# A change to a kernel

A Trainium2 kernel in raw Bass. Each change is traced through the code before it is run; then its result is given, and at the end why.

## The inputs

From the reference program:

~~~python
kernel_name = 'mk_gnn_resnorm_d4_gnn_r8_10d1a4'
~~~

The reference program's inputs, by name, type and shape:

~~~text
x: float32 [1250, 512]
src: int32 [21250]
dst: int32 [21250]
edge_attr_512: float32 [21250, 512]
L0_gnn_W1: float32 [512, 512]
L0_gnn_b1: float32 [512]
L0_gnn_W2: float32 [512, 512]
L0_gnn_b2: float32 [512]
L1_gnn_W1: float32 [512, 256]
L1_gnn_b1: float32 [256]
L1_gnn_W2: float32 [256, 512]
L1_gnn_b2: float32 [512]
L2_gnn_W: float32 [512, 512]
L2_gnn_b: float32 [512]
L3_gnn_W1: float32 [512, 512]
L3_gnn_b1: float32 [512]
L3_gnn_W2: float32 [512, 512]
L3_gnn_b2: float32 [512]
L3_gnn_gamma: float32 [512]
L3_gnn_beta: float32 [512]
~~~

## The kernel

This version passes the check below. Parts that the changes do not touch are left out, as marked.

~~~python
from contextlib import ExitStack
import concourse.bass as bass
from concourse import mybir
F32 = mybir.dt.float32
F32R = mybir.dt.float32r
BF16 = mybir.dt.bfloat16
F16 = mybir.dt.float16
I32 = mybir.dt.int32
ALU = mybir.AluOpType
ACT = mybir.ActivationFunctionType
AX = mybir.AxisListType
P = 128
N = 1250
D = 512
DH = 256
E = 21250
KC = D // P
NT = (N + P - 1) // P
TAIL = N - (NT - 1) * P
TPG = 4
GE = P * TPG
NG = (E + GE - 1) // GE
LAST = E - (NG - 1) * GE
LAST_P, LAST_R = divmod(LAST - P * 2, 2)
W = 38
NCODE = NT * W
CH = 418
CS = CH - 2
NCH = 3
CUTS = [(0, CH), (CH, 2 * CS + 2), (2 * CS + 2, N)]
BLOCK_SPAN = 7
BE = 256
NB = GE // BE
EW = 32
RING = 9
RING_C = 3
HOTS = 4
XRING = 3
ROWS_A = 32
Z_POOL, Z_DVE, Z_ACT = 2, 4, 8
FLAG_AT = 33
ACT_LOS = (2, 1, 2, 1)
NPAIR = NG // 2
LATE = 9
TURN_X = (18, 23)
GROUP_CUTS = (8, 16, 22, 28, 34, 38, NG)
GNODES, SLACK = 30, 24
NODE_CUTS = [0] + [GNODES * g - SLACK for g in GROUP_CUTS[:-1]] + [N]
NCUT = len(NODE_CUTS) - 1
SOON = 16
CMAX = max(b - a for a, b in zip(NODE_CUTS, NODE_CUTS[1:]))
XTILES = 4
TLAG = 3
BN_PARTS = ((0, 2 * P), (2 * P, 6 * P), (6 * P, N))
LN_SETS = ((0, 2), (2, 4), (4, 6), (6, 8), (8, 9), (9, 10))
PE_SUMS = (2, 3, 5, 6, 8, 9)
EPS = 1e-5
assert LAST_P == 1 and LAST_R == 0 and CS * (NCH - 1) + CH == N and NCODE <= 512 and NG == 2 + NT * HOTS and NG % 2 == 0 and NB * EW * 2 == P and not any(g % 2 for g in GROUP_CUTS)
assert BLOCK_SPAN * GE + 1 <= 4096 and BE < LAST < GE and (TPG * 2 + 3) * NG <= 512
def rows(j):
    return P if j < NT - 1 else TAIL
def gnn_kernel(nc, x, src, dst, edge_attr, w01, b01, w02, b02, w11, b11, w12, b12, w2, b2,
               w31, b31, w32, b32, gamma, beta, out, x3_dram):
    with ExitStack() as ctx:
        cursor = [(nc.sbuf_base + 31) // 32 * 32]
        def place(nbytes):
            at = cursor[0]
            cursor[0] += (nbytes + 31) // 32 * 32
            return at
        def at(name, shape, dtype, offset):
            return nc.alloc_sbuf_tensor_at(name, shape, dtype, offset=offset)
        def sb(name, shape, dtype):
            size = 2 if dtype in (BF16, F16) else 4
            n = 1
            for s in shape[1:]:
                n *= s
            return at(name, shape, dtype, place(n * size))
        def sem(name):
            return ctx.enter_context(nc.semaphore(name))
# ... lines 80 to 87 left out
        w2_s = sb("w2_s", [P, KC, D], F32)
        w01_s, w02_s = (at(n, [P, KC, D], F32, r_w + i * KC * D * 4) for i, n in enumerate(("w01_s", "w02_s")))
        w31_s, w32_s = (at(n, [P, KC, D], F32, r_w + i * KC * D * 4) for i, n in enumerate(("w31_s", "w32_s")))
        counts = at("counts", [P, NT, N], F32R, r_c)
        countsT = at("countsT", [P, NT, N], F32R, r_a)
        counts_x = at("counts_x", [P, NT, N], F32, r_c)
        countsT_x = at("countsT_x", [P, NT, N], F32, r_a)
        def f32(ap):
            return ap if ap.dtype == F32 else ap.bitcast(F32)
        def diagonal_of(c):
            main = c[:, :, :].rearrange("p j n -> p (j n)")[:, 0:(NT - 1) * (N + P)].rearrange("p (j r) -> p j r", r=N + P)[:, :, 0:P]
            return main, c[:, NT - 1, (NT - 1) * P:N]
        xT0 = at("xT0", [P, KC, N], F32, r_z)
        u_hi = at("u_hi", [P, NT, D], F32R, r_h)
# ... lines 102 to 148 left out
        def ea_slot(i):
            early = z2_lo_at // (TPG * D * 4)
            if early <= i < early + RING_C:
                return at(f"ea{i}", [P, TPG, D], F32, r_c + (XRING + i - early) * TPG * D * 4)
            return at(f"ea{i}", [P, TPG, D], F32, r_a + (i if i < early else i - RING_C) * TPG * D * 4)
# ... lines 154 to 162 left out
        cols = sb("cols", [P, 5, KC], F32)
# ... lines 164 to 169 left out
        hot_w = at("hot_w", [P, RING, TPG, EW], F32, w11_at)
        assert RING * TPG * EW <= 3 * D and w11_at + 4 * D * 4 <= w2_at
        zn = at("zn", [P, 2, D], F32, w2_at)
        h1 = at("h1", [P, KC, CMAX], F32, w2_at + 2 * D * 4)
        assert 2 * D + KC * CMAX <= KC * D
        base_i = sb("base_i", [1, 1 + NB, NG], I32)
# ... lines 176 to 190 left out
        degt = sb("degt", [P, 4, NT], F32)
        bn_st = sb("bn_st", [P, KC, NCUT, 6], F32)
        bn_mv = sb("bn_mv", [P, KC, 2], F32)
        bn_t = sb("bn_t", [P, 4, KC], F32)
        assert cursor[0] <= nc.sbuf_usable_end, cursor[0] - nc.sbuf_usable_end
        ps = ctx.enter_context(nc.psum_tensor("ps", [P, 8, 512], F32))
# ... lines 197 to 226 left out
        x3_copied = sem("x3_copied")
        pre_done, h1_ready, h2_done = sem("pre_done"), sem("h1_ready"), sem("h2_done")
        ea_loaded = [sem(f"ea_loaded{i}") for i in range(RING)]
        xg_loaded = [[sem(f"xg_loaded{i}_{r}") for r in range(TPG)] for i in range(XRING)]
# ... lines 231 to 237 left out
        w02_split, w2_split = sem("w02_split"), sem("w2_split")
        h1_hi0_ready, h1_f0_ready, z2_hi_ready = sem("h1_hi0_ready"), sem("h1_f0_ready"), sem("z2_hi_ready")
        h2_ready, bn_step, bn_sq, bn_ready = (
            sem("h2_ready"), sem("bn_step"), sem("bn_sq"), sem("bn_ready"))
        bn_calc, mv3_set = sem("bn_calc"), sem("mv3_set")
        std3_ready, rstd3_ready, nmr3_ready = sem("std3_ready"), sem("rstd3_ready"), sem("nmr3_ready")
        hn_dve, hn_act = sem("hn_dve"), sem("hn_act")
        def last_sum(j):
            return ps[0:rows(j), (j + 4) % 8, :] if j in PE_SUMS else xn[0:rows(j), j, :]
        out_stored = sem("out_stored")
        def node_rows(t):
            return t[0:(NT - 1) * P, :].rearrange("(j p) d -> p j d", p=P)
        def w_view(t):
            return t.rearrange("(k p) n -> p k n", p=P)
        def feature_cols(t):
            return t.rearrange("(c p) -> p c", p=P)
        def ea_rows(g):
            return edge_attr[g * GE:(g + 1) * GE, :].rearrange("(b p r) d -> p b (r d)", b=NB, r=2)
        def at_chunk(q):
            return GROUP_CUTS[q] + (1 if NCUT - 3 <= q < NCUT - 1 else 3)
        def pair_at(m):
            return 2 * m + (3 if m >= SOON else 4)
        def chunk_of(j):
            return (j * P + rows(j) - 1) // CS if j < NT - 1 else NCH - 1
        def act_lo(g):
            return range(TPG - ACT_LOS[g % HOTS], TPG)
        def tile_rows(g, r):
            return LAST_P if g == NG - 1 and r >= 2 else P
        def halves(i):
            return 2 * i, 2 * i + 1
        def chunk_ready(q):
            return 2 * GROUP_CUTS[q]
        def load_rows(queue, name, t):
            for a, b in ((0, ROWS_A), (ROWS_A, NG - 1)):
                queue.dma_start(row[name][a:b, :], t[a * GE:b * GE].rearrange("(g e) -> g e", e=GE)).then_inc(rows_loaded[name], 16)
            queue.dma_start(row[name][NG - 1:NG, 0:LAST], t[(NG - 1) * GE:E].rearrange("(a e) -> a e", a=1)).then_inc(rows_loaded[name], 16)
        block = ctx.enter_context(nc.Block())
        @block.sync
        def _(sp):
# ... lines 277 to 282 left out
            sp.dma_start(xn[0:TAIL, NT - 1, :], x[(NT - 1) * P:N, :]).then_inc(x_loaded[3], 16)
            sp.dma_start(cols[:, 0, :], feature_cols(b01), allow_slow_non_contiguous=True).then_inc(cols_loaded, 16)
            sp.dma_start(w02_s[:, :, :], w_view(w02)).then_inc(w02_loaded, 16)
            for t, b in ((b02_b, b02), (b11_b, b11), (b12_b, b12), (b2_b, b2)):
# ... lines 287 to 289 left out
            sp.dma_start(w2_s[:, :, :], w_view(w2)).then_inc(w2_loaded, 16)
            for i, b in enumerate((b31, b32, gamma, beta)):
                sp.dma_start(cols[:, 1 + i, :], feature_cols(b), allow_slow_non_contiguous=True).then_inc(cols_loaded, 16)
            sp.wait_ge(g_ready, NT)
            sp.dma_start(w31_s[:, :, :], w_view(w31)).then_inc(w3_loaded, 16)
            sp.dma_start(w32_s[:, :, :], w_view(w32)).then_inc(w3_loaded, 16)
            sp.wait_ge(agg_done[2], NCH * KC)
            def load(g):
                s = g % RING
                if g >= RING:
                    sp.wait_ge(scat_done, g - RING + 1)
                if g < NG - 1:
                    sp.dma_start(ea[s][:, :, :].rearrange("p (b r) d -> p b (r d)", b=NB), ea_rows(g)).then_inc(ea_loaded[s], 16)
                    return
                e0 = g * GE
                sp.dma_start(ea[s][:, 0:2, :].rearrange("p r d -> p (r d)"),
                             edge_attr[e0:e0 + BE, :].rearrange("(p r) d -> p (r d)", r=2)).then_inc(ea_loaded[s], 16)
                sp.dma_start(ea[s][0:LAST_P, 2:4, :].rearrange("p r d -> p (r d)"),
                             edge_attr[e0 + BE:e0 + BE + 2 * LAST_P, :].rearrange("(p r) d -> p (r d)", r=2)).then_inc(ea_loaded[s], 16)
# ... lines 309 to 342 left out
            def lo_hots(g):
                slot = g % HOTS
                if g >= HOTS:
                    pool.wait_ge(cnt_done, g - HOTS + 1)
                for r in range(act_lo(g)[0]):
                    ins = pool.tensor_scalar(hot_lo[:, slot, r, :], iota_n[:, 0:P], src_loT[:, r, g:g + 1], None, ALU.is_equal)
                ins.then_inc(lo_ready, 1)
# ... lines 350 to 376 left out
                def fix_load(g, r, attrs):
                    n = g * TPG + r
                    pool.tensor_copy(idx4[:, 0, 0:1], srcT_i[:, r:r + 1, bass.ds(g, 1)].rearrange("p a b -> p (a b)")).then_inc(fix_idx, 1)
                    pool.wait_ge(fix_idx, n + 1)
                    pool.sem_inc(idx_seen, 1)
                    pool.indirect_dma_start(out=xg[:, 0, 0, :], out_offset=None, in_=x3_dram[:, :],
                                            in_offset=bass.IndirectOffsetOnAxis(ap=idx4[:, 0, 0:1], axis=0)).then_inc(fix_x, 16)
                    pool.dma_start(xg[0:attrs.shape[0], 1, 0, :], attrs).then_inc(fix_e, 16)
                    pool.wait_ge(fix_added, n * KC + KC + 1)
# ... lines 386 to 393 left out
            def gather(g):
                slot = g % XRING
                for r in range(TPG if g < NG - 1 else 2):
                    if g >= XRING:
                        pool.wait_ge(add_done, TPG * (g - XRING) + r + 1)
                    pool.indirect_dma_start(out=xg[:, slot, r, :], out_offset=None, in_=x3_dram[:, :],
                                            in_offset=bass.IndirectOffsetOnAxis(ap=srcT_i[:, r, g:g + 1], axis=0)).then_inc(xg_loaded[slot][r], 16)
# ... lines 401 to 403 left out
        def _(act):
            def evac_T(n, j, dst_t):
                act.wait_ge(xT_done, n + 1)
                act.copy(dst_t[:, :, P * j:P * j + rows(j)],
                         ps[:, n % 2, :].rearrange("p (c n) -> p c n", c=KC)[:, :, 0:rows(j)]).then_inc(xT_evac, 1)
# ... lines 409 to 422 left out
            def act_hots(g):
                slot = g % HOTS
                if g >= HOTS:
                    act.wait_ge(cnt_done, g - HOTS + 1)
                for i, r in enumerate(act_lo(g)):
                    act.activation(hot_abs[:, slot, i, :], iota_n[:, 0:P], ACT.Abs, bias=src_loT[:, r, g:g + 1], scale=-1.0).then_inc(abs_ready, 1)
                for i, r in enumerate(act_lo(g)):
                    abs_made[0] += 1
                    act.wait_ge(abs_ready, abs_made[0])
                    ins = act.activation(hot_lo[:, slot, r, :], hot_abs[:, slot, i, :], ACT.Relu, bias=one_s[:, 0:1], scale=-1.0)
                ins.then_inc(act_lo_ready, 1)
            def evac_u(j):
                act.wait_ge(u_done, j + 1)
                act.copy(u_hi[0:rows(j), j, :], ps[0:rows(j), 2 + j % 2, :])
                act.copy(u_f[0:rows(j), j, :], ps[0:rows(j), 2 + j % 2, :]).then_inc(u_evac, 1)
# ... lines 438 to 448 left out
            def evac_agg(layer, nc_, emit):
                with act.Fori(0, NCH) as i:
                    for cc in range(nc_):
                        act.wait_ge(agg_done[layer], i * nc_ + cc + 1)
                        emit(cc, bass.ds(i * CS, CH))
# ... lines 454 to 461 left out
            def sqrt_var(n):
                act.wait_ge(ln_step, 2 * n + 2)
                act.activation(std[:, n % 2:n % 2 + 1], mv[:, n % 2, 1:2], ACT.Sqrt, bias=eps_s[:, 0:1]).then_inc(std_ready, 1)
            def copy_x1(j):
                act.wait_ge(xT_done, NT + j + 1)
                if j >= XTILES:
                    act.wait_ge(g_done, j - XTILES + 1)
                act.copy(x1_hi[:, j % XTILES, :, 0:rows(j)],
                         ps[:, 4 + j % 2, :].rearrange("p (c n) -> p c n", c=KC)[:, :, 0:rows(j)]).then_inc(x1_hi_ready, 1)
            def norm_and_turn(cT):
                for j in range(NT - 1):
                    sqrt_var(j)
                for t in range(3 * NT):
                    j, q = divmod(t, 3)
                    act.wait_ge(t_done, t + 1)
                    n0, n1 = 4 * P * q, min(4 * P * (q + 1), N)
                    act.copy(cT[0:rows(j), j, n0:n1], ps[0:rows(j), t % 4, 0:n1 - n0]).then_inc(t_evac, 1)
                    if t == 2:
                        sqrt_var(NT - 1)
                    if t in TURN_X:
                        copy_x1(TURN_X.index(t))
# ... lines 483 to 488 left out
            def relu_g(j):
                act.wait_ge(g_read, j + 1)
                act.activation(g_hi[0:rows(j), j, :], g_f[0:rows(j), j % 4, :], ACT.Relu)
                act.activation(g_f[0:rows(j), j % 4, :], g_f[0:rows(j), j % 4, :], ACT.Relu).then_inc(g_relu, 1)
            for j in range(len(TURN_X), NT):
                copy_x1(j)
# ... lines 495 to 504 left out
            def scale_x(j):
                act.wait_ge(x_ready, NT + j + 1)
                if j >= 2:
                    act.wait_ge(xs_ready, j - 1)
                if j == 0:
                    act.wait_ge(deg_ready, 1)
                act.activation(xs_f[0:rows(j), j % 2, :], xn[0:rows(j), j, :], ACT.Copy, scale=deg[0:rows(j), 1, j:j + 1])
                act.activation(xs_hi[0:rows(j), j, :], xn[0:rows(j), j, :], ACT.Copy, scale=deg[0:rows(j), 1, j:j + 1]).then_inc(xs_done, 1)
# ... lines 513 to 529 left out
            act.copy(hT[:, :, :], x3T[:, :, :]).then_inc(x3_copied, 1)
            def rectify(g):
                s = g % RING
                act.wait_ge(add_done, TPG * g + TPG)
                if g < NG - 1:
                    act.activation(ea[s][:, :, :], ea[s][:, :, :], ACT.Relu).then_inc(relu_done, 1)
                    return
                act.activation(ea[s][:, 0:2, :], ea[s][:, 0:2, :], ACT.Relu)
                act.activation(ea[s][0:LAST_P, 2:4, :], ea[s][0:LAST_P, 2:4, :], ACT.Relu).then_inc(relu_done, 1)
            def evac_pair(m):
                act.wait_ge(scat_done, 2 * m + 2)
                if m >= 2:
                    act.wait_ge(turn_done, m - 1)
                act.copy(zn[:, m % 2, :], ps[:, 4 + m % 2, :]).then_inc(zn_ready, 1)
            def hidden_chunk(q, f):
                n = NODE_CUTS[q + 1] - NODE_CUTS[q]
                act.wait_ge(pre_done, q * KC + f + 1)
                if q and f == 0:
                    act.wait_ge(h2_done, q * KC)
                act.activation(h1[:, f, 0:n], ps[:, 2 + f % 2, 0:n], ACT.Relu, bias=cols[:, 1, f:f + 1]).then_inc(h1_ready, 1)
            for g in range(NG + LATE):
                if g < NG:
                    rectify(g)
                if g % 2 == 0 and 2 <= g <= NG:
                    evac_pair(g // 2 - 1)
                for q in range(NCUT):
                    if g in (at_chunk(q) + 1, at_chunk(q) + 2):
                        for f in halves(g - at_chunk(q) - 1):
                            hidden_chunk(q, f)
            act.wait_ge(bn_step, 2 * KC)
            act.activation(bn_t[:, 0, :], bn_mv[:, :, 1:2].rearrange("p c a -> p (c a)"), ACT.Sqrt, bias=eps_s[:, 0:1]).then_inc(bn_sq, 1)
            act.wait_ge(bn_ready, 1)
            for n0, n1 in BN_PARTS:
                for cc in range(KC // 2, KC):
                    ins = act.activation(hT[:, cc, n0:n1], hT[:, cc, n0:n1], ACT.Identity, bias=bn_t[:, 3, cc:cc + 1], scale=bn_t[:, 2, cc:cc + 1])
                ins.then_inc(hn_act, 1)
            def normalise(i):
                act.wait_ge(nmr3_ready, i + 1)
                for j in range(*LN_SETS[i]):
                    act.activation(xn[0:rows(j), j, :], last_sum(j), ACT.Identity, bias=nmr3[0:rows(j), j:j + 1],
                                   scale=rstd3[0:rows(j), j:j + 1]).then_inc(x_ready, 1)
            for i, (a, b) in enumerate(LN_SETS):
                act.wait_ge(ln_step, 2 * (3 * NT + b))
                act.activation(std3[:, a:b], mv3[:, a:b, 1:2].rearrange("p j a -> p (j a)"), ACT.Sqrt, bias=eps_s[:, 0:1]).then_inc(std3_ready, 1)
                if i:
                    normalise(i - 1)
            normalise(len(LN_SETS) - 1)
        @block.vector
        def _(dve):
            steps = [0]
            def step(ins):
                steps[0] += 1
                ins.then_inc(prep, 1)
                dve.wait_ge(prep, steps[0])
            dve.memset(row["dst_i"][ROWS_A:NG, BE:GE], -1).then_inc(row_pad, 1)
            dve.memset(row["src_i"][ROWS_A:NG, BE:GE], 0).then_inc(row_pad, 1)
# ... lines 586 to 599 left out
            srcT = tabT[:, TPG:2 * TPG, :]
            step(dve.tensor_scalar(hiT_i[:, :, :], srcT_i[:, :, :], P.bit_length() - 1, None, ALU.logical_shift_right))
            dve.scalar_tensor_tensor(out=src_loT[:, :, :], in0=hiT_i[:, :, :], scalar=float(-P), in1=srcT,
                                     op0=ALU.mult, op1=ALU.add).then_inc(idx_ready, 1)
# ... lines 604 to 610 left out
            def counts_check(i):
                if i == 0:
                    dve.tensor_scalar(ltT[:, :, :], codeT[:, :, :], 1.0, None, ALU.is_ge).then_inc(checked, 1)
                if i == 1:
                    dve.wait_ge(checked, 1)
# ... lines 616 to 626 left out
                if i == 5:
                    dve.wait_ge(checked, 4)
                    dve.tensor_scalar(flag3[:, 2:3], flag3[:, 1:2], float(E), None, ALU.is_lt).then_inc(checked, 1)
                if i == 6:
                    dve.wait_ge(checked, 5)
# ... lines 632 to 636 left out
            def edge_windows():
                valid = valid_w[:, :, :]
                step(dve.tensor_tensor(relwT[:, :, :].rearrange("p (b r) g -> p b r g", b=NB), dstT.rearrange("p (b r) g -> p b r g", b=NB),
                                       base2_b.unsqueeze(2).to_broadcast([P, NB, 2, NG]), ALU.subtract))
                step(dve.tensor_scalar(valid, relwT[:, :, :], 0.0, None, ALU.is_ge))
                step(dve.scalar_tensor_tensor(out=valid, in0=relwT[:, :, :], scalar=float(EW), in1=valid, op0=ALU.is_lt, op1=ALU.mult))
                dve.tensor_reduce(bad_col[:, 1:2], valid.rearrange("p t g -> p (t g)"), AX.X, ALU.add).then_inc(bad_ready, 1)
            def order_check():
                lo_b, hi_b = (tabT[0:1, 2 * TPG + i, :] for i in (1, 2))
                cut1 = NG + NG - 1
                dve.tensor_tensor(gap[:, 0:NG], hi_b, lo_b, ALU.subtract)
                dve.tensor_tensor(gap[:, NG:cut1], lo_b[:, 1:NG], hi_b[:, 0:NG - 1], ALU.subtract)
                step(dve.tensor_tensor(gap[:, cut1:cut1 + NG // 2 - 1], lo_b[:, 2:NG:2],
                                       iota_n[0:1, 2 * GNODES - SLACK:GNODES * NG - SLACK:2 * GNODES], ALU.subtract))
                step(dve.tensor_reduce(flag3[:, 0:1], gap[:, :], AX.X, ALU.min))
            def join_flags():
                dve.wait_ge(bad_turned, 2)
                step(dve.tensor_reduce(flag3[:, 1:2], ps[0:1, 2, 0:P], AX.X, ALU.add))
                step(dve.tensor_scalar(flag3[:, 2:3], flag3[:, 1:2], float(E), None, ALU.is_lt))
                step(dve.scalar_tensor_tensor(out=flag3[:, 3:4], in0=flag3[:, 0:1], scalar=0.0, in1=flag3[:, 2:3],
                                              op0=ALU.is_lt, op1=ALU.max))
                dve.tensor_copy(flag_i[:, 1:2], flag3[:, 3:4]).then_inc(flag_ready, 1)
            dve.wait_ge(consts, 6)
            def code_hots(g):
                slot = g % HOTS
                if g >= HOTS:
                    dve.wait_ge(cnt_done, g - HOTS + 1)
                for r in range(TPG):
                    ins = dve.tensor_scalar(hot_code[:, slot, r, :], iota_c[:, :], codeT[:, r, g:g + 1], None, ALU.is_equal)
                ins.then_inc(hot_ready, 1)
            def add_counts(g):
                base = dve.value_load(base_i[0:1, 0, g:g + 1], min_val=0, max_val=N - W)
                if g + 2 < NG:
                    code_hots(g + 2)
                dve.wait_ge(cnt_done, g + 1)
                if g:
                    dve.wait_ge(cnt_added, g)
                win = counts[:, :, bass.ds(base, W)]
                dve.tensor_tensor(win, ps[:, 4 + g % HOTS, 0:NCODE].rearrange("p (h w) -> p h w", h=NT), f32(win), ALU.add).then_inc(cnt_added, 1)
            def low_u(j):
                dve.wait_ge(u_evac, j + 1)
                dve.tensor_tensor(u_lo[0:rows(j), j, :], u_f[0:rows(j), j, :], f32(u_hi[0:rows(j), j, :]),
                                  ALU.subtract).then_inc(u_ready, 1)
# ... lines 680 to 690 left out
            def diagonal(c, op, done):
                for d, i in zip(diagonal_of(c), (ident[:, :].unsqueeze(1).to_broadcast([P, NT - 1, P]), ident[:, 0:TAIL])):
                    dve.tensor_tensor(d, f32(d), i, op).then_inc(done, 1)
            def low_h0(c):
                for n in range(NCH * KC):
                    i, cc = divmod(n, KC)
                    nodes = slice(i * CS, i * CS + CH)
                    dve.wait_ge(h1_hi0_ready, n + 1)
                    dve.tensor_scalar(h1_f0[:, n % 2, :], ps[:, cc, 0:CH], cols[:, 0, cc:cc + 1], 0.0, ALU.add, ALU.max).then_inc(h1_f0_ready, 1)
                    dve.wait_ge(h1_f0_ready, n + 1)
                    dve.tensor_tensor(h1_lo0[:, cc, nodes], h1_f0[:, n % 2, :], h1_hi0[:, cc, nodes].bitcast(F32),
# ... lines 702 to 706 left out
            def in_degrees(c, cT):
                dve.tensor_reduce(deg[:, 2, 0:NT - 1], f32(cT[:, 0:NT - 1, :]), AX.X, ALU.add).then_inc(deg_step, 1)
                dve.tensor_reduce(deg[0:TAIL, 2, NT - 1:NT], f32(cT[0:TAIL, NT - 1, :]), AX.X, ALU.add).then_inc(deg_step, 1)
                diagonal(c, ALU.subtract, diag_taken)
# ... lines 711 to 714 left out
            with dve.If(irregular > 0):
# ... lines 716 to 718 left out
                with dve.Fori(0, TPG * NG) as t:
                    dve.tensor_scalar(fixc_dst[:, :], iota_n[:, :], ends[:, bass.ds(t, 1)], None, ALU.is_equal)
                    for h in range(NT):
                        dve.tensor_scalar(fixc_src[:, 0:rows(h)], iota_n[:, P * h:P * h + rows(h)],
                                          ends[:, bass.ds(t + TPG * NG, 1)], None, ALU.is_equal).then_inc(fixc_hot, 1)
                        dve.wait_ge(fixc_done, t * NT + h + 1)
                        for q, (n0, n1) in enumerate(CUTS):
# ... lines 726 to 736 left out
            def ln_begin(n, j, y_sum):
                dve.wait_ge(y_done, n + 1)
                y_sum(xn[0:rows(j), j, :], ps[0:rows(j), 4 + n % 2, :]).then_inc(y_read, 1)
                dve.wait_ge(y_read, n + 1)
                dve.bn_stats(stats[0:rows(j), n % 2, :], xn[0:rows(j), j, :]).then_inc(ln_step, 1)
                dve.wait_ge(ln_step, 2 * n + 1)
                dve.bn_aggr(mv[0:P if j < NT - 1 else TAIL, n % 2, :], stats[0:rows(j), n % 2, :]).then_inc(ln_step, 1)
            def ln_finish(n, j):
                dve.wait_ge(std_ready, n + 1)
                dve.reciprocal(rstd[0:rows(j), n % 2:n % 2 + 1], std[0:rows(j), n % 2:n % 2 + 1]).then_inc(rstd_ready, 1)
                dve.wait_ge(rstd_ready, n + 1)
                dve.tensor_scalar(xn[0:rows(j), j, :], xn[0:rows(j), j, :], mv[0:rows(j), n % 2, 0:1], rstd[0:rows(j), n % 2:n % 2 + 1],
                                  ALU.subtract, ALU.mult).then_inc(x_ready, 1)
            def layer_norm(layer, before, y_sum):
                for j in range(NT):
                    before(j)
                    ln_begin(NT * layer + j, j, y_sum(j))
                    if j:
                        ln_finish(NT * layer + j - 1, j - 1)
                ln_finish(NT * layer + NT - 1, NT - 1)
            def plus_x(j):
                return lambda xr, y: dve.tensor_tensor(xr, y, xr, ALU.add)
            layer_norm(0, lambda j: dve.wait_ge(xb_ready[0], j + 1), plus_x)
            edge_windows()
            order_check()
            def hidden_in(j):
                dve.wait_ge(x1_hi_ready, j + 1)
                dve.tensor_tensor(x1_lo[:, j % XTILES, :, 0:rows(j)], ps[:, 4 + j % 2, :].rearrange("p (c n) -> p c n", c=KC)[:, :, 0:rows(j)],
                                  x1_hi[:, j % XTILES, :, 0:rows(j)].bitcast(F32), ALU.subtract).then_inc(xT_evac, 1)
            def hidden_out(j):
                dve.wait_ge(g_done, j + 1)
                if j >= 4:
                    dve.wait_ge(g_ready, j - 3)
                dve.tensor_tensor(g_f[0:rows(j), j % 4, :], ps[0:rows(j), 6 + j % 2, 0:DH], b11_b[0:rows(j), :], ALU.add).then_inc(g_read, 1)
                dve.wait_ge(xT_done, NT + j + 1)
                dve.scalar_tensor_tensor(out=xn[0:rows(j), j, :], in0=b12_b[0:rows(j), :], scalar=deg[0:rows(j), 0, j:j + 1],
                                         in1=xn[0:rows(j), j, :], op0=ALU.mult, op1=ALU.add).then_inc(xb_ready[1], 1)
# ... lines 774 to 806 left out
            with dve.If(irregular > 0):
                with dve.Fori(0, NG) as g:
                    for rr in range(TPG):
                        n = g * TPG + rr
                        if rr == 0:
                            dve.wait_ge(fix_x, g * (16 * TPG) + 16)
                            dve.wait_ge(fix_e, g * (16 * TPG) + 16)
                        else:
                            dve.wait_ge(fix_x, g * (16 * TPG) + 16 * (rr + 1))
                            dve.wait_ge(fix_e, g * (16 * TPG) + 16 * (rr + 1))
                        dve.tensor_tensor(xg[:, 0, 0, :], xg[:, 0, 0, :], xg[:, 1, 0, :], ALU.add).then_inc(fix_msg, 1)
                        dve.wait_ge(fix_msg, n * 2 + 1)
                        dve.tensor_scalar(xg[:, 0, 0, :], xg[:, 0, 0, :], 0.0, None, ALU.max)
                        dve.tensor_scalar(fix_hot[:, :], iota_n[:, :],
                                          tabT[:, rr:rr + 1, bass.ds(g, 1)].rearrange("p a b -> p (a b)"), None,
                                          ALU.is_equal).then_inc(fix_msg, 1)
                        for cc in range(KC):
                            dve.wait_ge(fix_done, n * KC + cc + 1)
                            for q, (n0, n1) in enumerate(CUTS):
                                ins = dve.tensor_tensor(x3T[:, cc, n0:n1], ps[:, q, 0:n1 - n0], x3T[:, cc, n0:n1], ALU.add)
                            ins.then_inc(fix_added, 1)
                            dve.wait_ge(fix_added, n * KC + cc + 2)
                dve.memset(base_i[:, 1:1 + NB, :], N - EW).then_inc(win_cleared, 1)
                dve.memset(relwT[:, :, :], -1.0).then_inc(win_cleared, 1)
                dve.wait_ge(win_cleared, 2)
            dve.memset(mv3[:, :, :], 1.0).then_inc(mv3_set, 1)
            def add_rows(g):
                s, slot = g % RING, g % XRING
                dve.wait_ge(ea_loaded[s], 16 * (g // RING + 1) + 16 * (g == NG - 1))
                for r in range(TPG):
                    if g == NG - 1 and r >= 2:
                        dve.wait_ge(end_loaded[r - 2], 16)
                    else:
                        dve.wait_ge(xg_loaded[slot][r], 16 * (g // XRING + 1))
                    n = tile_rows(g, r)
                    dve.tensor_tensor(ea[s][0:n, r, :], ea[s][0:n, r, :], xg[0:n, slot, r, :], ALU.add).then_inc(add_done, 1)
                if g >= RING:
                    dve.wait_ge(scat_done, g - RING + 1)
                dve.tensor_tensor(hot_w[:, s, :, :], iota_n[:, 0:EW].unsqueeze(1).to_broadcast([P, TPG, EW]),
                                  relwT[:, :, g:g + 1].to_broadcast([P, TPG, EW]), ALU.is_equal).then_inc(win_ready, 1)
            def add_pair(m):
                bases = [dve.value_load(base_i[0:1, 1 + j % NB, 2 * m + j // NB:2 * m + j // NB + 1], min_val=0, max_val=N - EW)
                         for j in range(4)]
                dve.wait_ge(turn_done, m + 1)
                for j in range(4):
                    if m or j:
                        dve.wait_ge(win_added, 4 * m + j)
                    win = x3T[:, :, bass.ds(bases[j], EW)]
                    dve.tensor_tensor(win, win, ps[:, 6 + m % 2, :].rearrange("p (c w) -> p c w", c=KC)[:, :, EW * j:EW * j + EW],
                                      ALU.add).then_inc(win_added, 1)
            def add_chunk(q, cc):
                n0, n1 = NODE_CUTS[q], NODE_CUTS[q + 1]
                n = q * KC + cc
                dve.wait_ge(h2_done, n + 1)
                dve.scalar_tensor_tensor(out=hT[:, cc, n0:n1], in0=ps[:, cc % 2, 0:n1 - n0], scalar=cols[:, 2, cc:cc + 1],
                                         in1=hT[:, cc, n0:n1], op0=ALU.add, op1=ALU.add).then_inc(h2_ready, 1)
                dve.wait_ge(h2_ready, n + 1)
                ins = dve.bn_stats(bn_st[:, cc, q, :], hT[:, cc, n0:n1])
                if q == NCUT - 1:
                    ins.then_inc(bn_step, 1)
            for g in range(NG + LATE):
                if g < NG:
                    add_rows(g)
                for m in range(NPAIR):
                    if g == pair_at(m):
                        add_pair(m)
                for q in range(NCUT - 1):
                    if g in (at_chunk(q) + 5, at_chunk(q) + 7):
                        for cc in halves((g - at_chunk(q) - 5) // 2):
                            add_chunk(q, cc)
            for cc in range(KC):
                add_chunk(NCUT - 1, cc)
                dve.wait_ge(bn_step, 2 * cc + 1)
                dve.bn_aggr(bn_mv[:, cc, :], bn_st[:, cc, :, :].rearrange("p q s -> p (q s)")).then_inc(bn_step, 1)
            dve.wait_ge(bn_sq, 1)
            dve.reciprocal(bn_t[:, 1, :], bn_t[:, 0, :]).then_inc(bn_calc, 1)
            dve.wait_ge(bn_calc, 1)
            dve.tensor_tensor(bn_t[:, 2, :], bn_t[:, 1, :], cols[:, 3, :], ALU.mult).then_inc(bn_calc, 1)
            dve.wait_ge(bn_calc, 2)
            dve.tensor_tensor(bn_t[:, 1, :], bn_mv[:, :, 0:1].rearrange("p c a -> p (c a)"), bn_t[:, 2, :], ALU.mult).then_inc(bn_calc, 1)
            dve.wait_ge(bn_calc, 3)
            dve.tensor_tensor(bn_t[:, 3, :], cols[:, 4, :], bn_t[:, 1, :], ALU.subtract).then_inc(bn_ready, 1)
            dve.wait_ge(bn_ready, 1)
            dve.wait_ge(mv3_set, 1)
            def apply_bn(i):
                n0, n1 = BN_PARTS[i]
                for cc in range(KC // 2):
                    ins = dve.tensor_scalar(hT[:, cc, n0:n1], hT[:, cc, n0:n1], bn_t[:, 2, cc:cc + 1], bn_t[:, 3, cc:cc + 1], ALU.mult, ALU.add)
                ins.then_inc(hn_dve, 1)
            def last_stats(j):
                n = 3 * NT + j
                dve.wait_ge(y_done, n + 1)
                if j not in PE_SUMS:
                    dve.tensor_tensor(xn[0:rows(j), j, :], ps[0:rows(j), (j + 4) % 8, :], xn[0:rows(j), j, :], ALU.add).then_inc(y_read, 1)
                    dve.wait_ge(y_read, 3 * NT + sum(i not in PE_SUMS for i in range(j + 1)))
                dve.bn_stats(stats[0:rows(j), n % 2, :], last_sum(j)).then_inc(ln_step, 1)
                dve.wait_ge(ln_step, 2 * n + 1)
                dve.bn_aggr(mv3[0:rows(j), j, :], stats[0:rows(j), n % 2, :]).then_inc(ln_step, 1)
            def last_scale(i):
                a, b = LN_SETS[i]
                dve.wait_ge(std3_ready, i + 1)
                dve.reciprocal(rstd3[:, a:b], std3[:, a:b]).then_inc(rstd3_ready, 1)
                dve.wait_ge(rstd3_ready, i + 1)
                dve.scalar_tensor_tensor(out=nmr3[:, a:b], in0=mv3[:, a:b, 0:1].rearrange("p j a -> p (j a)"), scalar=-1.0, in1=rstd3[:, a:b],
                                         op0=ALU.mult, op1=ALU.mult).then_inc(nmr3_ready, 1)
            apply_bn(0)
            apply_bn(1)
            for i, (a, b) in enumerate(LN_SETS):
                for j in range(a, b):
                    last_stats(j)
                if i == 0:
                    apply_bn(2)
                else:
                    last_scale(i - 1)
            last_scale(len(LN_SETS) - 1)
        @block.tensor
        def _(pe):
            def transpose_x(n, j, src_t, ready, bank=0):
                ready(j)
                if n >= 2:
                    pe.wait_ge(xT_evac, n - 1)
                for cc in range(KC):
                    ins = pe.transpose(ps[:, bank + n % 2, P * cc:P * cc + rows(j)], src_t[0:rows(j), j, P * cc:P * cc + P],
                                       ident[0:rows(j), 0:rows(j)])
                ins.then_inc(xT_done, 1)
# ... lines 932 to 943 left out
            def turn_x(j):
                transpose_x(j, j, xn, lambda j: pe.wait_ge(x_loaded[j // 3], 16))
            turn_x(0)
            turn_x(1)
            def count_group(g):
                slot = g % HOTS
                pe.wait_ge(hot_ready, g + 1)
                pe.wait_ge(lo_ready, g + 1)
                pe.wait_ge(act_lo_ready, g + 1)
                if g >= HOTS:
                    pe.wait_ge(cnt_added, g - HOTS + 1)
                for r in range(TPG):
                    ins = pe.matmul(ps[:, 4 + slot, 0:NCODE], hot_lo[:, slot, r, :], hot_code[:, slot, r, :],
                                    start=(r == 0), stop=(r == TPG - 1))
                ins.then_inc(cnt_done, 1)
# ... lines 959 to 977 left out
            def general_counts():
                pe.sem_inc(fixc_added, 1)
                with pe.Fori(0, TPG * NG) as t:
                    for h in range(NT):
                        pe.wait_ge(fixc_hot, t * NT + h + 1)
                        pe.wait_ge(fixc_added, t * NT + h + 1)
                        for q, (n0, n1) in enumerate(CUTS):
                            ins = pe.matmul(ps[0:rows(h), 4 + q, 0:n1 - n0], fixc_src[:, 0:rows(h)], fixc_dst[:, n0:n1],
                                            start=True, stop=True)
                        ins.then_inc(fixc_done, 1)
            def aggregate(layer, blocks, parts, adj, ready):
                def products(parts, rhs, cc, n, first, last):
                    pairs = [(part, j) for j in range(NT) for part in parts]
                    for m, (part, j) in enumerate(pairs):
                        if cc == 0 and part is parts[0]:
                            pe.wait_ge(ready[0] if first else ready[1], j + 1)
                        ins = pe.matmul(ps[:, cc, 0:CH], part[0:rows(j), j, P * cc:P * cc + P], rhs[0:rows(j), j, n],
                                        start=(first and m == 0), stop=(last and m == len(pairs) - 1))
                    if last:
                        ins.then_inc(agg_done[layer], 1)
                def chunks(parts, rhs):
                    with pe.Fori(0, NCH) as i:
                        n = bass.ds(i * CS, CH)
                        for cc in range(blocks):
                            pe.wait_ge(agg_evac[layer], i * blocks + cc + 1)
                            products(parts if layer else parts[0:1], rhs, cc, n, True, layer > 0)
                        if layer == 0:
                            for cc in range(blocks):
                                products(parts[1:2], rhs, cc, n, False, True)
                chunks(parts, adj)
            def project(parts, kc, j, n):
                if n >= 2:
                    pe.wait_ge(y_read, n - 1)
                pairs = [(act_t, w, k) for act_t, w in parts for k in range(kc)]
                for m, (act_t, w, k) in enumerate(pairs):
                    ins = pe.matmul(ps[0:rows(j), 4 + n % 2, :], act_t[:, k, P * j:P * j + rows(j)], w[:, k, :],
                                    start=(m == 0), stop=(m == len(pairs) - 1))
                ins.then_inc(y_done, 1)
            def turn_x1(j):
                transpose_x(NT + j, j, xn, lambda j: pe.wait_ge(x_ready, j + 1), 4)
            def turn_counts(c):
                for t in range(3 * NT):
                    j, q = divmod(t, 3)
                    if t in TURN_X:
                        pe.wait_ge(y_read, NT)
                        turn_x1(TURN_X.index(t))
                    if t >= 4:
                        pe.wait_ge(t_evac, t - 3)
                    for i in range(4 * q, min(4 * q + 4, NT)):
                        ins = pe.transpose(ps[0:rows(j), t % 4, P * (i - 4 * q):P * (i - 4 * q) + rows(i)],
                                           f32(c[0:rows(i), i, P * j:P * j + rows(j)]), ident[0:rows(i), 0:rows(i)])
                    ins.then_inc(t_done, 1)
            def hidden(j):
                pe.wait_ge(xT_evac, NT + j + 1)
                if j >= 2:
                    pe.wait_ge(g_read, j - 1)
                pairs = [(t, w, k) for t, w in ((x1_hi, w11_hi), (x1_hi, w11_lo), (x1_lo, w11_hi)) for k in range(KC)]
                for m, (t, w, k) in enumerate(pairs):
                    ins = pe.matmul(ps[0:rows(j), 6 + j % 2, 0:DH], t[:, j % XTILES, k, 0:rows(j)], w[:, k, :],
                                    start=(m == 0), stop=(m == len(pairs) - 1))
                ins.then_inc(g_done, 1)
            def through_layers(regular):
                c, cT = (counts, countsT) if regular else (counts_x, countsT_x)
                def cut(*parts):
                    return [part if regular else part[:, :, :].bitcast(F32) for part in parts]
# ... lines 1043 to 1090 left out
            with pe.If(irregular > 0):
                pe.wait_ge(xT_evac, 3 * NT)
                pe.sem_inc(fix_added, 1)
                with pe.Fori(0, NG) as g:
                    for r in range(TPG):
                        n = g * TPG + r
                        pe.wait_ge(fix_msg, n * 2 + 2)
                        for cc in range(KC):
                            pe.wait_ge(fix_added, n * KC + cc + 1)
                            for q, (n0, n1) in enumerate(CUTS):
                                ins = pe.matmul(ps[:, q, 0:n1 - n0], xg[:, 0, 0, P * cc:P * cc + P], fix_hot[:, n0:n1],
                                                start=True, stop=True)
# ... lines 1103 to 1105 left out
            pe.wait_ge(w3_loaded, 32)
            def scatter(g):
                pe.wait_ge(relu_done, g + 1)
                pe.wait_ge(win_ready, g + 1)
                if g % 2 == 0 and g >= 4:
                    pe.wait_ge(zn_ready, g // 2 - 1)
                for r in range(2):
                    for b in range(NB):
                        at_w = EW * (g % 2 * NB + b)
                        ins = pe.matmul(ps[at_w:at_w + EW, 4 + g // 2 % 2, :], hot_w[:, g % RING, 2 * b + r, :], ea[g % RING][:, 2 * b + r, :],
                                        start=(r == 0), stop=(r == 1))
                ins.then_inc(scat_done, 1)
            def turn(m):
                pe.wait_ge(zn_ready, m + 1)
                if m >= 2:
                    pe.wait_ge(win_added, 4 * (m - 1))
                for cc in range(KC):
                    ins = pe.transpose(ps[:, 6 + m % 2, P * cc:P * cc + P], zn[:, m % 2, P * cc:P * cc + P], ident[:, :])
                ins.then_inc(turn_done, 1)
            def pre_chunk(q, f):
                n0, n1 = NODE_CUTS[q], NODE_CUTS[q + 1]
                if f == 0:
                    pe.wait_ge(win_added, chunk_ready(q))
                if q * KC + f >= 2:
                    pe.wait_ge(h1_ready, q * KC + f - 1)
                for k in range(KC):
                    ins = pe.matmul(ps[:, 2 + f % 2, 0:n1 - n0], w31_s[:, k, P * f:P * f + P], x3T[:, k, n0:n1],
                                    start=(k == 0), stop=(k == KC - 1))
                ins.then_inc(pre_done, 1)
            def out_chunk(q, cc):
                n = NODE_CUTS[q + 1] - NODE_CUTS[q]
                pe.wait_ge(h1_ready, q * KC + KC)
                if q * KC + cc >= 2:
                    pe.wait_ge(h2_ready, q * KC + cc - 1)
                for k in range(KC):
                    ins = pe.matmul(ps[:, cc % 2, 0:n], w32_s[:, k, P * cc:P * cc + P], h1[:, k, 0:n],
                                    start=(k == 0), stop=(k == KC - 1))
                ins.then_inc(h2_done, 1)
            for g in range(NG + LATE):
                if g < NG:
                    scatter(g)
                if g % 2 == 0 and 2 <= g <= NG:
                    turn(g // 2 - 1)
                for q in range(NCUT):
                    if g in (at_chunk(q), at_chunk(q) + 1):
                        for f in halves(g - at_chunk(q)):
                            pre_chunk(q, f)
                    if g in (at_chunk(q) + 3, at_chunk(q) + 5):
                        for cc in halves((g - at_chunk(q) - 3) // 2):
                            out_chunk(q, cc)
            for j in range(NT):
                for i, (n0, n1) in enumerate(BN_PARTS):
                    if n0 == j * P:
                        pe.wait_ge(hn_dve, i + 1)
                        pe.wait_ge(hn_act, i + 1)
                if j >= 8:
                    pe.wait_ge(y_read, 3 * NT + sum(i not in PE_SUMS for i in range(j - 7)))
                y = ps[0:rows(j), (j + 4) % 8, :]
                if j in PE_SUMS:
                    for cc in range(KC):
                        cols_c = slice(P * cc, P * cc + P)
                        pe.matmul(y[:, cols_c], ident[0:rows(j), 0:rows(j)], xn[0:rows(j), j, cols_c], start=True, stop=False)
                        ins = pe.matmul(y[:, cols_c], hT[:, cc, P * j:P * j + rows(j)], ident[:, :], start=False, stop=True)
                else:
                    for cc in range(KC):
                        ins = pe.transpose(y[:, P * cc:P * cc + P], hT[:, cc, P * j:P * j + rows(j)], ident[:, :])
                ins.then_inc(y_done, 1)
_INS = ['x', 'src', 'dst', 'edge_attr_512', 'L0_gnn_W1', 'L0_gnn_b1', 'L0_gnn_W2', 'L0_gnn_b2', 'L1_gnn_W1', 'L1_gnn_b1',
        'L1_gnn_W2', 'L1_gnn_b2', 'L2_gnn_W', 'L2_gnn_b', 'L3_gnn_W1', 'L3_gnn_b1', 'L3_gnn_W2', 'L3_gnn_b2',
        'L3_gnn_gamma', 'L3_gnn_beta']
_OUTS = [((1250, 512), 'float32')]
def kernel(**inputs):
# ... lines 1178 to 1183 left out
    for name in _INS:
        a = _np.ascontiguousarray(inputs[name])
        arrays[f"in_{name}_dram"] = a
        args.append(nc.dram_tensor(f"in_{name}_dram", a.shape, _mybir.dt.from_np(a.dtype), kind="ExternalInput").ap())
    for i, (shape, dtype) in enumerate(_OUTS):
        dt = _mybir.dt.from_np(_np.dtype(dtype))
        args.append(nc.dram_tensor(f"out_{i}_dram", shape, dt, kind="ExternalOutput").ap())
    args.append(nc.dram_tensor("x3_dram", (1250, 512), _mybir.dt.float32, kind="Internal").ap())
    gnn_kernel(nc, *args)
    r = _run(nc, [arrays], core_ids=[0])
    got = tuple(r.results[0][f"out_{i}_dram"] for i in range(len(_OUTS)))
    return got[0]
~~~

## The check

Each version is built for the chip and then run in the instruction-level simulator with its race detector on. The run must end, and the outputs must be finite and agree with the reference within bounds. A version can fail by a data race, a semaphore race, a deadlock, NaN or inf, wrong values, a read of memory that it has not written, or a refusal by the build. The simulator fills memory that was never written with NaN and refuses most reads of bytes that still belong to an earlier tile.

## Change 1, to the kernel above

~~~diff
--- before.py
+++ after.py
@@ -41,13 +41,19 @@
 FLAG_AT = 33
 ACT_LOS = (2, 1, 2, 1)
 NPAIR = NG // 2
-LATE = 9
 TURN_X = (18, 23)
-GROUP_CUTS = (8, 16, 22, 28, 34, 38, NG)
+GROUP_CUTS = (8, 16, 22, 28, 34, 38, 40, NG)
 GNODES, SLACK = 30, 24
 NODE_CUTS = [0] + [GNODES * g - SLACK for g in GROUP_CUTS[:-1]] + [N]
 NCUT = len(NODE_CUTS) - 1
 SOON = 16
+TURN_SOON = 18
+PRE_AT = ((11, 12), (19, 20), (25, 26), (31, 32), (35, 36), (38, 39), (40, 40))
+HIDDEN_AT = ((12, 13), (20, 21), (26, 27), (32, 33), (36, 37), (39, 40))
+OUT_AT = ((14, 16), (22, 24), (28, 30), (34, 36), (37, 38))
+ADD_AT = ((16, 18), (24, 26), (30, 32), (36, 38), (39, 40), (41, None))
+H1_COL = [0] * 6 + [NODE_CUTS[6] - NODE_CUTS[5], 0]
+H1_FREE = [0, 1, 2, 3, 4, 5, 5, 6]
 CMAX = max(b - a for a, b in zip(NODE_CUTS, NODE_CUTS[1:]))
 XTILES = 4
 TLAG = 3
@@ -253,8 +259,8 @@
             return t.rearrange("(c p) -> p c", p=P)
         def ea_rows(g):
             return edge_attr[g * GE:(g + 1) * GE, :].rearrange("(b p r) d -> p b (r d)", b=NB, r=2)
-        def at_chunk(q):
-            return GROUP_CUTS[q] + (1 if NCUT - 3 <= q < NCUT - 1 else 3)
+        def pieces(steps, g):
+            return [(q, 2 * i + c) for q, at_step in enumerate(steps) for i in range(2) if at_step[i] == g for c in range(2)]
         def pair_at(m):
             return 2 * m + (3 if m >= SOON else 4)
         def chunk_of(j):
@@ -545,17 +551,23 @@
                 n = NODE_CUTS[q + 1] - NODE_CUTS[q]
                 act.wait_ge(pre_done, q * KC + f + 1)
                 if q and f == 0:
-                    act.wait_ge(h2_done, q * KC)
-                act.activation(h1[:, f, 0:n], ps[:, 2 + f % 2, 0:n], ACT.Relu, bias=cols[:, 1, f:f + 1]).then_inc(h1_ready, 1)
-            for g in range(NG + LATE):
-                if g < NG:
-                    rectify(g)
-                if g % 2 == 0 and 2 <= g <= NG:
+                    act.wait_ge(h2_done, H1_FREE[q] * KC)
+                act.activation(h1[:, f, H1_COL[q]:H1_COL[q] + n], ps[:, 2 + f % 2, 0:n], ACT.Relu, bias=cols[:, 1, f:f + 1]).then_inc(h1_ready, 1)
+            for g in range(NG):
+                rectify(g)
+                if g % 2 == 0 and 2 <= g < 2 * TURN_SOON + 2:
                     evac_pair(g // 2 - 1)
-                for q in range(NCUT):
-                    if g in (at_chunk(q) + 1, at_chunk(q) + 2):
-                        for f in halves(g - at_chunk(q) - 1):
-                            hidden_chunk(q, f)
+                for q, f in pieces(HIDDEN_AT, g):
+                    hidden_chunk(q, f)
+                    if g == 2 * TURN_SOON + 1 and f == KC - 1:
+                        evac_pair(TURN_SOON)
+                if g == 2 * TURN_SOON + 3:
+                    evac_pair(TURN_SOON + 1)
+            for f in range(KC):
+                hidden_chunk(NCUT - 2, f)
+            evac_pair(NPAIR - 1)
+            for f in range(KC):
+                hidden_chunk(NCUT - 1, f)
             act.wait_ge(bn_step, 2 * KC)
             act.activation(bn_t[:, 0, :], bn_mv[:, :, 1:2].rearrange("p c a -> p (c a)"), ACT.Sqrt, bias=eps_s[:, 0:1]).then_inc(bn_sq, 1)
             act.wait_ge(bn_ready, 1)
@@ -833,7 +845,7 @@
             def add_rows(g):
                 s, slot = g % RING, g % XRING
                 dve.wait_ge(ea_loaded[s], 16 * (g // RING + 1) + 16 * (g == NG - 1))
-                for r in range(TPG):
+                for r in range(TPG) if g < NG - 1 else (2, 3, 0, 1):
                     if g == NG - 1 and r >= 2:
                         dve.wait_ge(end_loaded[r - 2], 16)
                     else:
@@ -864,16 +876,22 @@
                 ins = dve.bn_stats(bn_st[:, cc, q, :], hT[:, cc, n0:n1])
                 if q == NCUT - 1:
                     ins.then_inc(bn_step, 1)
-            for g in range(NG + LATE):
-                if g < NG:
-                    add_rows(g)
-                for m in range(NPAIR):
+            for g in range(NG):
+                add_rows(g)
+                for m in range(TURN_SOON):
                     if g == pair_at(m):
                         add_pair(m)
-                for q in range(NCUT - 1):
-                    if g in (at_chunk(q) + 5, at_chunk(q) + 7):
-                        for cc in halves((g - at_chunk(q) - 5) // 2):
-                            add_chunk(q, cc)
+                if g == 2 * TURN_SOON + 2:
+                    add_pair(TURN_SOON)
+                if g == NG - 1:
+                    add_pair(NPAIR - 2)
+                for q, cc in pieces(ADD_AT, g):
+                    add_chunk(q, cc)
+            add_chunk(NCUT - 3, 2)
+            add_pair(NPAIR - 1)
+            add_chunk(NCUT - 3, 3)
+            for cc in range(KC):
+                add_chunk(NCUT - 2, cc)
             for cc in range(KC):
                 add_chunk(NCUT - 1, cc)
                 dve.wait_ge(bn_step, 2 * cc + 1)
@@ -1138,21 +1156,37 @@
                 if q * KC + cc >= 2:
                     pe.wait_ge(h2_ready, q * KC + cc - 1)
                 for k in range(KC):
-                    ins = pe.matmul(ps[:, cc % 2, 0:n], w32_s[:, k, P * cc:P * cc + P], h1[:, k, 0:n],
+                    ins = pe.matmul(ps[:, cc % 2, 0:n], w32_s[:, k, P * cc:P * cc + P], h1[:, k, H1_COL[q]:H1_COL[q] + n],
                                     start=(k == 0), stop=(k == KC - 1))
                 ins.then_inc(h2_done, 1)
-            for g in range(NG + LATE):
-                if g < NG:
-                    scatter(g)
-                if g % 2 == 0 and 2 <= g <= NG:
+            for g in range(NG):
+                if g in (2 * TURN_SOON + 2, 2 * TURN_SOON + 4):
                     turn(g // 2 - 1)
-                for q in range(NCUT):
-                    if g in (at_chunk(q), at_chunk(q) + 1):
-                        for f in halves(g - at_chunk(q)):
-                            pre_chunk(q, f)
-                    if g in (at_chunk(q) + 3, at_chunk(q) + 5):
-                        for cc in halves((g - at_chunk(q) - 3) // 2):
-                            out_chunk(q, cc)
+                scatter(g)
+                if g % 2 == 0 and 2 <= g < 2 * TURN_SOON + 2:
+                    turn(g // 2 - 1)
+                if g == NG - 2:
+                    for cc in range(2):
+                        out_chunk(NCUT - 3, cc)
+                for q, f in pieces(PRE_AT, g):
+                    if g == NG - 4:
+                        continue
+                    pre_chunk(q, f)
+                for q, cc in pieces(OUT_AT, g):
+                    out_chunk(q, cc)
+                if g == NG - 4:
+                    for q, f in pieces(PRE_AT, g):
+                        pre_chunk(q, f)
+            out_chunk(NCUT - 3, 2)
+            turn(NPAIR - 1)
+            out_chunk(NCUT - 3, 3)
+            out_chunk(NCUT - 2, 0)
+            for f in range(KC):
+                pre_chunk(NCUT - 1, f)
+            for cc in range(1, KC):
+                out_chunk(NCUT - 2, cc)
+            for cc in range(KC):
+                out_chunk(NCUT - 1, cc)
             for j in range(NT):
                 for i, (n0, n1) in enumerate(BN_PARTS):
                     if n0 == j * P:
~~~

### Trace

1. The hunks in diff order, with NG = 42 (asserted as 2 + NT * HOTS), KC = 4, NPAIR = 21.
 - Constants: LATE is dropped. GROUP_CUTS gains 40, so NODE_CUTS = 0, 216, 456, 636, 816, 996, 1116, 1176, 1250 and NCUT = 8. New tables are PRE_AT, HIDDEN_AT, OUT_AT, ADD_AT, H1_COL, H1_FREE and TURN_SOON = 18.
 - `at_chunk` becomes `pieces(steps, g)`.
 - ACT: `hidden_chunk` waits on `H1_FREE[q] * KC` of h2_done and writes h1 at column H1_COL[q]. The loop order is new and evac_pair(18) to evac_pair(20) move.
 - DVE: the last add_rows takes r in the order 2, 3, 0, 1. add_pair(18) to add_pair(20) and the late add_chunks move.
 - PE: out_chunk reads h1 at H1_COL. turn, pre_chunk and out_chunk are re-ordered over banks 6/7, 2/3 and 0/1.

2. Cuts and shapes. Chunk widths are 216, 240, 180, 180, 180, 120, 60 and 74, so CMAX stays 240. bn_st grows by KC * 6 * 4 = 96 bytes per partition, which is small. The bn_aggr input becomes 8 groups of six, and q runs 0 to 7, so each group is written before bn_aggr. Is node 1176 a safe cut? order_check subtracts `iota_n[0:1, 2 * GNODES - SLACK:GNODES * NG - SLACK:2 * GNODES]`, whose values are 36, 96, ..., 1176, from lo_b at even groups. Group 40 is therefore bounded by 1176, and the fallback base N - EW = 1218 also lies above it.

3. h1 columns. H1_COL = [0]*6 + [120, 0]. Chunk 5 uses columns 0:120, chunk 6 uses 120:180, and chunk 7 uses 0:74. Can chunk 6 overwrite columns still being read? Its last earlier reader is chunk 4 (0:180). H1_FREE[6] = 5 asks for h2_done >= 20, which is all of chunks 0 to 4. Chunk 7 asks for 24, which ends chunk 5's reads. The columns are safe, and 180 <= 240.

4. Last add_rows. With g = 41 the order is r = 2, 3, 0, 1. `rectify` waits add_done >= 168, the whole group, and gather's largest threshold is TPG * 38 + 2, so no listener depends on the order inside group 41. The loads that raise end_loaded are in lines left out, so what they wait on is not judged here. On the printed lines the reorder holds.

5. Expansion of `pieces`. For each q, `for i in range(2) if at_step[i] == g for c in range(2)` yields (q, 2i), (q, 2i+1).
 - PRE_AT[4] = (35, 36) gives pre(4,0), pre(4,1) at g = 35 and pre(4,2), pre(4,3) at g = 36.
 - HIDDEN_AT[4] = (36, 37) gives hidden(4,0), hidden(4,1) at g = 36.
 - OUT_AT[3] = (34, 36) gives out(3,0), out(3,1) at 34 and out(3,2), out(3,3) at 36.

6. First trips of the new order. scatter(g) on PE needs rectify(g), which needs add_rows(g), so a PE item at g may rely on DVE and ACT items of g - 1.
 - Chunk 0: pre(0,0) at 11 needs win_added >= 16, and add_pair(3) ran at DVE g = 10. pre(0,2) at 12 needs h1_ready >= 1, which is hidden(0,0) at ACT 12, and that waits on pre_done only. out(0,2) at 16 needs h2_ready >= 1, which is add(0,0) at DVE 16, fed by out(0,0) at 14. These run.
 - Chunk 1: hidden(1,0) at 20 needs h2_done >= 4, and out(0,3) was issued at 16.

7. Middle trips. hidden(2,0) at 26 needs h2_done >= 8, and out(1,3) was at 24. hidden(3,0) at 32 needs 12, and out(2,3) was at 30. pre(3,2) at 32 needs h1_ready >= 13, which is hidden(3,0). In each case the out pieces precede the step in which the hidden piece is needed.

8. Chunk 4 at g = 36. Does the same separation hold there? OUT_AT[3] has its second step at 36, the very step of HIDDEN_AT[4][0] and PRE_AT[4][1].
 - PE at g = 36 runs scatter(36), then turn(17), since 36 < 38. Then comes `for q, f in pieces(PRE_AT, g):`. The guard `if g == NG - 4: continue` tests 38, so it does not skip 36. pre_chunk(4, 2) is met before `for q, cc in pieces(OUT_AT, g):`.
 - pre_chunk(4, 2) has `pe.wait_ge(h1_ready, q * KC + f - 1)` = 17. Chunks 0 to 3 give 16 increments, so the 17th is hidden(4,0).
 - ACT at g = 36 runs rectify(36) and evac_pair(17), which needs scat_done >= 36 and turn_done >= 16, both already met. Then hidden_chunk(4, 0) waits pre_done >= 17, met by pre(4,0) at 35, and `act.wait_ge(h2_done, H1_FREE[q] * KC)` = 4 * 4 = 16.
 - h2_done so far: chunks 0 to 2 give 12, and out(3,0), out(3,1) at 34 give 2, for 14. The two missing increments are out(3,2) and out(3,3), which stand on PE's stream after pre_chunk(4, 2).

9. Can anything break the cycle? h2_done is raised only by out_chunk, and h1_ready only by hidden_chunk on ACT. The Trainium skill's TensorE page allows only LDWEIGHTS to be pulled ahead, while matmuls stay in program order. A stalled wait in PE's stream therefore keeps out_chunk(3, 2) from issuing. ACT's queue is strict FIFO by the same page. PE waits for ACT's hidden(4,0), ACT waits for PE's out(3,3), and neither moves.

10. How the earlier order avoided it. The old loop went over q ascending, with pre and out inside one q. At g = 36 it met out(3,2), out(3,3) under q = 3 before pre(4,2) under q = 4. The new code splits the two kinds into separate loops and puts PRE first; only g = 38 has the order turned round.

11. Remaining places, briefly. turn(18) before scatter(38) needs zn_ready >= 19, which is evac_pair(18) on ACT at g = 37 after hidden(4,3), and win_added >= 68, which is add_pair(16) at DVE 35. Turns 0 to 20, evac_pairs 0 to 20 and add_pairs 0 to 20 each appear once and in order. The late out and add chunks are also sequential in q and cc. None of these is reached, since the stall comes at g = 36.

12. Weighing. The cycle follows from fixed stream order and exact counts (h1_ready 16 against 17, h2_done 14 against 16), whatever the timing or data. No race was found on the steps before it, where banks 0/1, 2/3, 4/5 and 6/7 keep their waits. The forecast is that PE and ACT wait for each other at g = 36 and the run never ends.

Verdict before the run: it deadlocks (chance of passing: 3 in 100).

### Result

The version deadlocked.

~~~text
DeadlockException: Deadlock detected!
simulate(): machine quiescent with 42 timeline(s) still parked — deadlock:
  core 0 I-10200: parked on SemWait { wait: SyncWait { sync_type: semaphore, id: 96, ant_name: Some("barrier_Pool_Activation_PE_DVE_SP_gather"), wait_mode: sem_ge_imm, wait_value: Some(4), wait_reg: None }, receive_overhead_ns: 8 }
  core 0 I-2293: parked on SemWait { wait: SyncWait { sync_type: semaphore, id: 173, ant_name: Some("h2_done"), wait_mode: sem_ge_imm, wait_value: Some(16), wait_reg: None }, receive_overhead_ns: 8 }
  core 0 I-307: parked on SemWait { wait: SyncWait { sync_type: semaphore, id: 156, ant_name: Some("x_ready"), wait_mode: sem_ge_imm, wait_value: Some(31), wait_reg: None }, receive_overhead_ns: 0 }
  core 0 I-5914: parked on SemWait { wait: SyncWait { sync_type: semaphore, id: 203, ant_name: Some("turn_done"), wait_mode: sem_ge_imm, wait_value: Some(19), wait_reg: None }, receive_overhead_ns: 11 }
  core 0 I-9884: parked on SemWait { wait: SyncWait { sync_type: semaphore, id: 172, ant_name: Some("h1_ready"), wait_mode: sem_ge_imm, wait_value: Some(17), wait_reg: None }, receive_overhead_ns: 29 }
[cut]
~~~

## Trying a fix

Step 8 found it: `h1_ready` 17 is PE's `pre_chunk(4, 2)`, `h2_done` 16 ACT's `hidden_chunk(4, 0)`. Outputs must precede pre-chunks. Similarly, `out_chunk(4, 0)` at 37 needs `h2_ready` 15, behind DVE's `add_pair(18)` (`turn_done` 19), whose turn follows it; `ADD_AT[3]` must finish at 37.

~~~diff
--- before.py
+++ after.py
@@ -52,5 +52,5 @@
 HIDDEN_AT = ((12, 13), (20, 21), (26, 27), (32, 33), (36, 37), (39, 40))
 OUT_AT = ((14, 16), (22, 24), (28, 30), (34, 36), (37, 38))
-ADD_AT = ((16, 18), (24, 26), (30, 32), (36, 38), (39, 40), (41, None))
+ADD_AT = ((16, 18), (24, 26), (30, 32), (36, 37), (39, 40), (41, None))
 H1_COL = [0] * 6 + [NODE_CUTS[6] - NODE_CUTS[5], 0]
 H1_FREE = [0, 1, 2, 3, 4, 5, 5, 6]
@@ -1169,13 +1169,8 @@
                     for cc in range(2):
                         out_chunk(NCUT - 3, cc)
-                for q, f in pieces(PRE_AT, g):
-                    if g == NG - 4:
-                        continue
-                    pre_chunk(q, f)
                 for q, cc in pieces(OUT_AT, g):
                     out_chunk(q, cc)
-                if g == NG - 4:
-                    for q, f in pieces(PRE_AT, g):
-                        pre_chunk(q, f)
+                for q, f in pieces(PRE_AT, g):
+                    pre_chunk(q, f)
             out_chunk(NCUT - 3, 2)
             turn(NPAIR - 1)
~~~

Steps 36 and 38 alone hold both kinds of piece, so no other order moves. At 36, out(3,2) and out(3,3) need only DVE's adds of step 36, then `h2_done` reaches 16. At 37, add(3,2) and add(3,3) follow `add_pair(17)`, whose turn is already issued, so `h2_ready` reaches 16 before turn(18) is needed. Recounting steps 38 to 41 and the tail finds no further cycle. No bytes are added. The left-out loads and a hidden race remain the risk. Chance of passing: 86 in 100.

The patched version passed the check.

The run confirms that the two edits together end the stall; neither was run alone, nor on a chip. They cure it. Given up: `pre_chunk(4, 2)` and `pre_chunk(4, 3)` issuing ahead of the two outputs, and q = 3's last adds falling after `add_rows(38)`.

"Outputs must precede pre-chunks" is too broad: what the counts ask is out(3,2) and out(3,3) ahead of `pre_chunk(4, 2)`, while `pre_chunk(4, 0)` still issues ahead of them, at 35. "must finish at 37" is too strong: at 38, ahead of `add_pair(18)`, would do by the code. "Steps 36 and 38 alone" omits 40, where `if g == NG - 2:` issues outputs, in unchanged order.

## Why change 1 failed

The rule comes from the code: each engine issues its stream in order, so a wait can never be met when its missing increments stand behind it in its own stream, or behind another engine's wait that in turn needs an item behind the first wait. Before the change, PE's single ascending q loop put out(3,2) and out(3,3) ahead of pre(4,2) at g = 36. The same rule covers the second cycle, between PE at 37 and DVE at 38. A chip would hang too.

The trace in hindsight. The forecast was right, and step 8 decided it: its counts recompute.

Step 11 is false in "None of these is reached": DVE reached `add_pair(18)` at g = 38 and is parked there, and earlier turns and pairs had run. Step 11 also passed over the second cycle, through `out_chunk(4, 0)` at PE 37 and `add_chunk(3, 2)` at DVE 38. The patched version does not have it, since `(36, 37)` moves that add_chunk. Step 10's "only g = 38" leaves out g = 40, where the lines under `if g == NG - 2:` issue out pieces before the PRE_AT pieces. Step 4 left the end_loaded waits open; the failing run stops before them, but the patched version passes with the order 2, 3, 0, 1.

To carry over. When a software-pipelined schedule on several engines is re-tabulated, list each engine's items in issue order, the items placed outside the tables included. For each wait, find the item that raises the missing increments and follow the waits in front of that item: no such path may lead back to an item behind the first wait. After one cycle is found, carry the same check past it.
